# A change to a kernel

A Trainium2 kernel in raw Bass. Each change is traced through the code before it is run; then its result is given, and at the end why.

## The inputs

The reference program's inputs, by name, type and shape:

~~~text
x: float32 [6250, 128]
src: int32 [206250]
dst: int32 [206250]
edge_weight: float32 [206250]
L0_gnn_W: float32 [128, 128]
L0_gnn_W_gate: float32 [128, 1]
L0_gnn_b_gate: float32 [1]
L1_gnn_W: float32 [128, 128]
L1_gnn_b: float32 [128]
L2_gnn_W_msg: float32 [256, 128]
L2_gnn_b_msg: float32 [128]
L2_gnn_W_upd: float32 [256, 128]
L2_gnn_b_upd: float32 [128]
L3_gnn_hyperedge_weight: float32 [6250]
L3_gnn_W: float32 [128, 128]
L3_gnn_b: float32 [128]
L3_gnn_gamma: float32 [128]
L3_gnn_beta: float32 [128]
~~~

## The kernel

This version passes the check below. Parts that the changes do not touch are left out, as marked.

~~~python
from contextlib import ExitStack
import concourse.bass as bass
import numpy as np
from concourse import mybir
from concourse.bass import IndirectOffsetOnAxis
F32, I32, BF16, F16 = mybir.dt.float32, mybir.dt.int32, mybir.dt.bfloat16, mybir.dt.float16
ALU = mybir.AluOpType
ACT = mybir.ActivationFunctionType
AX = mybir.AxisListType
P = 128
NODES, EDGES = 6250, 206250
TILES = -(-NODES // P)
LAST = NODES - (TILES - 1) * P
WD = 2
WCOLS = WD * TILES
GROUPS = 25
# ... lines 17 to 21 left out
WEIGHTS = 2
HOT_SLOTS = 3
ALIGN = 16
SAMPLES = 102
RUN = ALIGN * SAMPLES
ROWS = P * SAMPLES
BLOCKS = P // ALIGN
FILLED = EDGES // RUN
NO_NODE = 16384
FITS = P // ALIGN - 1
LOW = 2048.0
TOGETHER = 4
# ... lines 34 to 39 stand in the diff
THREE = -(-TILES // 3)
PARTS = 2 * P + 2
EPS = 1e-5
SLOTS = 6
LAP = 2 * SLOTS
W_UP, H_UP = 256.0, 64.0
W_MAX, W0_MAX = 2.0, 4.0
SET = 7
FOURS = -(-TILES // 4)
HALVES = 2 * TILE_HOTS
FULL = TILES + TILES % 2
# ... lines 51 to 54 left out
TURN_UNITS = (2, 4, 6, 8, 9, 11, 13, 15)
TURNS = len(TURN_UNITS)
TURN_FIRST = TILES - TURNS
BY_DMA = (HALF_TILES[0], range(HALF_TILES[1].start, TURN_FIRST))
HOMES = (((0, 1), (2, 3)), ((4, 5), (0, 2)), ((1, 3), (4, 0)), ((5, 2), (1, 4)), ((3, 0), (5, 1)), ((2, 4), (3, 5)))
KEYS = 2 * P
# ... lines 61 to 80 left out
    part, at_ = divmod(2 * r, TURNS)
# ... lines 82 to 103 left out
def batch(m):
    return range(m * BATCH, min(m * BATCH + BATCH, GROUPS))
# ... lines 106 to 111 left out
class Chain:
    def __init__(self, eng, sem, start=0):
        self.eng, self.sem, self.start, self.n = eng, sem, start, 0
    def __call__(self, ins):
        self.n += 1
        ins.then_inc(self.sem, 1)
        self.eng.wait_ge(self.sem, self.start + self.n)
    def mark(self, ins):
        self.n += 1
        ins.then_inc(self.sem, 1)
        return self.start + self.n
    def wait(self, n):
        self.eng.wait_ge(self.sem, n)
def gnn_kernel(nc, x, src, dst, edge_weight, w0, wg0, bg0, w1, b1, wm, bm, wu, bu, hyper, w3, b3, gamma, beta, out):
    ctx = ExitStack()
    with ctx:
        sems = {}
        def s(name):
            if name not in sems:
                sems[name] = ctx.enter_context(nc.semaphore(name))
            return sems[name]
        place = [16512]
        def at(name, shape, dt, offset):
            size = int(np.prod(shape[1:])) * ESIZE[dt]
            return nc.alloc_sbuf_tensor_at(name, shape, dt, offset=offset), offset + -(-size // 32) * 32
        def keep(name, shape, dt):
            t, place[0] = at(name, shape, dt, place[0])
            return t
# ... lines 140 to 146 stand in the diff
        X = keep("X", [P, TILES, P], F32)
        ident = keep("ident", [P, P], F32)
        minus16 = keep("minus16", [P, P], F16)
        ident16 = keep("ident16", [P, P], F16)
        w0g = keep("w0g", [P, P + 1], F32)
# ... lines 152 to 159 left out
        stats = keep("stats", [P, TILES, 6], F32)
# ... lines 161 to 173 left out
        iota_c, o = at("iota_c", [P, TILES, WD, 2], F16, o)
        base1 = o
        hot_r, o = at("hot_r", [P, HOT_SLOTS, PAIRS, P, 2], F16, o)
        hot_c, o = at("hot_c", [P, HOT_SLOTS, PAIRS, 1 + WEIGHTS, WCOLS, 2], F16, o)
        stage, o = at("stage", [P, 2, PARTED, P], F16, o)
        wt_at = o
        wt, o = at("wt", [P, 6, WEIGHTS, len(HALF_TILES[1]), P], F16, o)
        g_in, o = at("g_in", [P, 4, 2 * P], F16, o)
# ... lines 182 to 191 stand in the diff
        wraw, r = at("wraw", [P, 7, P], F32, r)
        io_b, r = at("io_b", [P, P, 2], BF16, r)
        before, r = at("before", [P, P], F32, r)
        ones, r = at("ones", [P, P], F32, r)
        diff, r = at("diff", [P, P], I32, r)
        hrows, r = at("hrows", [P, P], F32, r)
# ... lines 198 to 215 stand in the diff
        hist, o = at("hist", [P, GROUPS], F32, o)
        tot, o = at("tot", [P, 3, GROUPS], F32, o)
        bad, o = at("bad", [P, 8], F32, o)
        first, o = at("first", [P, GROUPS], I32, o)
        basei, o = at("basei", [P, GROUPS], I32, o)
        basef, o = at("basef", [P, GROUPS], F32, o)
        gates, o = at("gates", [P, 3 * THREE], F32, o)
        pad_rows, o = at("pad_rows", [1, 2, PADDED - EDGES], I32, o)
# ... lines 224 to 227 left out
        a_turned, _ = at("a_turned", [P, SLOTS // 2, TILES, 2, P], F16, o)
# ... lines 229 to 241 left out
        acc, g = at("acc", [P, TILES, WIDE], F32, base0 + 60 * 1024)
        assert base0 + 60 * 1024 >= base0 + 32000 + TILES * P * 4 and g <= base0 + 2 * TILES * PARTS * 2 + SLOTS * FULL * P * 2
        rows_all, g = at("rows_all", [P, TILES, WIDE], F32, g)
# ... lines 245 to 254 left out
        OT, _ = at("OT", [P, TILES, P], F32, base0)
        ybig, _ = at("ybig", [P, 3, 4, P], F32, o2 - 2 * SET * P * 4)
        ps = ctx.enter_context(nc.psum_tensor("ps", [P, 8, 512], F32))
# ... lines 258 to 282 left out
        def _(sp):
            def run_in(to, of, over, done, nth):
                tail = P - P // 4
                sp.dma_start(to[0:tail, 0:RUN + over], bass.AP(of.tensor, 0, [[RUN, tail], [1, RUN + over]])).then_inc(s(done), 16)
                sp.wait_ge(s("run_pads"), nth)
                sp.dma_start(to[tail:FILLED, 0:RUN + over], bass.AP(of.tensor, tail * RUN, [[RUN, FILLED - tail], [1, RUN + over]])).then_inc(s(done), 16)
                sp.dma_start(to[FILLED:FILLED + 1, 0:EDGES - FILLED * RUN], vec(of[FILLED * RUN:EDGES])).then_inc(s(done), 16)
# ... lines 290 to 339 stand in the diff
                        sp.wait_ge(s(f"meta_in{n}"), 16)
                    for a, b in ((dst, dst_pad), (src, src_pad), (edge_weight.bitcast(I32), w_pad)):
                        sp.dma_start(b[0:EDGES].rearrange("(a b) -> a b", a=15), a.rearrange("(a b) -> a b", a=15)).then_inc(s("pad_in"), 16)
# ... lines 343 to 349 left out
                sp.wait_ge(s("g_stored"), 16 * SET)
                sp.wait_ge(s("meta_stored"), 32 * (BATCHES + 1))
                def hand_on(j, k, c):
                    b, pair = c % 2, pair_of(k, c)
                    if b:
                        sp.wait_ge(s("hot_ready"), j * TILE_HOTS + TILE_HOTS)
                        to = (c // 2 + 2) % 2
# ... lines 357 to 362 left out
                    def turn(a, done, turned):
                        part = slice(a * P, (a + 1) * P)
                        sp.wait_ge(s(done), (j + 1) * HALVES)
                        sp.dma_start(g_in[:, c % 4, part], slab(g_dram, j)[:, part]).then_inc(s(f"g_loaded{b}"), 16)
                        for half, tiles in enumerate(BY_DMA):
                            first = FULL + a * TILES + tiles.start
# ... lines 369 to 374 left out
                for a in range(WEIGHTS):
                    first = FULL + a * TILES + TURN_FIRST
# ... lines 377 to 423 left out
            for n in range(FOURS - 1):
                sp.wait_ge(s("x_out"), n + 1)
                sp.dma_start(out[n * 4 * P:(n + 1) * 4 * P].rearrange("(i p) f -> p i f", p=P), X[:, lot_tiles(n), :]).then_inc(s("out_stored"), 16)
            sp.wait_ge(s("x_out"), FOURS)
            sp.dma_start(out[(TILES - 1) * P:NODES], X[0:LAST, TILES - 1, :]).then_inc(s("out_stored"), 16)
            sp.wait_ge(s("out_stored"), 16 * FOURS)
        @block.gpsimd
        def _(pool):
            g = nc.gpsimd
            g.iota(io_b[:], pattern=[[1, P], [0, 2]], base=0, channel_multiplier=0, allow_small_or_imprecise_dtypes=True).then_inc(s("iotas"), 1)
            g.iota(diff[:], pattern=[[1, P]], base=0, channel_multiplier=-1).then_inc(s("iotas"), 1)
            g.iota(basei[:], pattern=[[-TILES * WD * P, GROUPS]], base=0, channel_multiplier=-TILES * WD).then_inc(s("iotas"), 1)
            g.memset(X[:, TILES - 1, :], 0.0).then_inc(s("x_zero"), 1)
            g.memset(hrows[:], 0.0).then_inc(s("x_zero"), 1)
            g.memset(cols[:, 5:6], EPS).then_inc(s("eps"), 1)
            g.memset(cols[:, 6:7], EPS / (LOW * LOW)).then_inc(s("eps"), 1)
            g.memset(pad_rows[0:1, 0, :], 0).then_inc(s("pads"), 1)
            g.memset(pad_rows[0:1, 1, :], NO_NODE).then_inc(s("pads"), 1)
            g.iota(iota_r[:], pattern=[[1, P], [0, 2]], base=0, channel_multiplier=0, allow_small_or_imprecise_dtypes=True).then_inc(s("iotas"), 1)
# ... lines 443 to 478 stand in the diff
                    pool.wait_ge(s("g_table"), 16 * (ph + 1))
                    with pool.Fori(0, CHUNKS):
                        pool.wait_ge(s("g_pick"), 1)
                        pool.sem_clear(s("g_pick"))
                        g.indirect_dma_start(out=picked[:], out_offset=None, in_=h_dram,
                                             in_offset=IndirectOffsetOnAxis(ap=pick[:, 0:1], axis=0)).then_inc(s(f"g_picked{ph}"), 16)
            branch(pool, layers)
        @block.tensor
        def _(pe):
            mm, tr = nc.tensor.matmul, nc.tensor.transpose
            pe.wait_ge(s("hot_samples"), 1)
# ... lines 490 to 504 stand in the diff
            mm(ps[:, 1, 2 * P:3 * P], wraw[:, 6], wraw[:, 3], start=True, stop=True).then_inc(s("w_ps"), 1)
            for j in range(TILES + 1):
# ... lines 507 to 511 left out
                if j >= 1:
                    t, lot = j - 1, (j - 1) // 3
                    pe.wait_ge(s("h0_copied"), t + 1)
# ... lines 515 to 521 stand in the diff
                with pe.Fori(0, CHUNKS) as c:
                    with pe.Fori(0, TILES) as j:
                        pe.wait_ge(s("g_hot"), (c + ph * CHUNKS) * TILES + j + 1)
                        mm(ps[:, 0, 0:WIDE], one_hot[:], picked[:], start=True, stop=True).then_inc(s("g_mm"), 1)
            def layers(general):
                def sum_some(n, cp, g, both=True):
# ... lines 528 to 531 left out
                    for i in tiles:
                        o = ps[:, 6 + e, (i - tiles.start) * P:(i - tiles.start + 1) * P]
                        for b in range(1 + both):
# ... lines 535 to 538 left out
                            last = mm(o, at_[:, 1], g_in[:, c % 4, 0:P], start=False, stop=True, skip_group_check=True)
# ... lines 540 to 543 left out
                def half_windows(j, b, c, u):
# ... lines 545 to 551 left out
                    if u in TURN_UNITS and later(j, 1):
                        part, first, _ = turned_block(TURN_UNITS.index(u))
                        pe.wait_ge(s("lo_done" if part else "hi_done"), j * HALVES)
                        for x in range(2):
                            last = tr(turn_room(bank + x), stage[:, 1 - b, FULL + part * TILES + first + x], ident16[:])
# ... lines 557 to 599 left out
                for ph in (1, 2, 3, 4):
# ... lines 601 to 611 left out
                    def step(j, k, c, ph=ph, moving=moving):
# ... lines 613 to 636 left out
                        if ph != 3 and on(j, 2):
# ... lines 638 to 642 left out
                            if ph == 1:
                                last = mm(o[:, 0:P], aggt[:, d % SLOTS, 0], w1t[:], start=True, stop=True)
                            elif ph == 2:
                                mm(o[:, 0:P], aggt[:, d % SLOTS, 0], w_s[:], start=True, stop=True)
                                last = mm(o[:, 0:2 * P], aggt[:, d % SLOTS, 1], w_h[:].rearrange("p a f -> p (a f)"), start=False, stop=True, skip_group_check=True)
                            else:
                                last = mm(o[:, 0:P], w3s[:], aggt[:, d % SLOTS, 0], start=True, stop=True)
# ... lines 650 to 658 left out
            for n in range(FOURS):
# ... lines 660 to 663 left out
                for i in range(tiles.stop - tiles.start):
                    last = tr(ps[:, 4 + n % 4, i * P:(i + 1) * P], ybig[:, n % 3, i], ident[:])
                last.then_inc(s("y_turned"), 1)
        @block.vector
        def _(dve):
            v = nc.vector
            tail = P - P // 4
            v.memset(dst_run[tail:P], NO_NODE).then_inc(s("run_pads"), 1)
            v.memset(w_run[tail:P], 0.0).then_inc(s("run_pads"), 1)
            v.memset(src_run[tail:P], 0).then_inc(s("run_pads"), 1)
            dve.wait_ge(s("iotas"), 3)
            v.tensor_scalar(ident[:], diff[:], 0, None, ALU.is_equal)
# ... lines 676 to 683 stand in the diff
            runs = dst_run[:, 0:RUN].rearrange("p (n a) -> p n a", a=ALIGN)[:, :, 0]
            v.tensor_scalar(smp[:, 0], runs, 1, P - 1, ALU.logical_shift_right, ALU.bitwise_and)
            ch(v.tensor_scalar(smp[:, 1], runs, 8, None, ALU.logical_shift_right))
            ch(v.tensor_copy(smpf[:], smp[:]))
            sample = lambda a, n: smpf[:, a].rearrange("p (f b) -> p f b", b=2).unsqueeze(2).to_broadcast([P, SAMPLES // 2, n, 2])
# ... lines 689 to 697 stand in the diff
                v.tensor_tensor(t49[:, 0], half(1), half(4), ALU.add)
                v.tensor_tensor(t49[:, 1], half(1), half(4), ALU.subtract)
                c(v.tensor_tensor(t49[:, 2], half(2), half(5), ALU.add))
                v.tensor_tensor(t49[:, 1], t49[:, 1], t49[:, 1], ALU.mult)
                c(v.tensor_scalar(t49[:, 2], t49[:, 2], 1.0 / P, EPS, ALU.mult, ALU.add))
                v.scalar_tensor_tensor(t49[:, 1], t49[:, 1], 0.25, t49[:, 2], ALU.mult, ALU.add).then_inc(s("var"), 1)
# ... lines 704 to 733 stand in the diff
            dve.wait_ge(s("w_ps"), 2)
            v.tensor_copy(w_s[:], ps[:, 1, 0:P])
            v.tensor_copy(w_h[:, 1], ps[:, 1, P:2 * P])
# ... lines 737 to 793 stand in the diff
            def degrees(c, scale=1.0):
                c(v.tensor_copy(indeg[:], extra[:, :, 0]))
                v.tensor_scalar(t49[:, 0], indeg[:], 1.0, None, ALU.max)
                c(v.tensor_scalar(t49[:, 1], indeg[:], 0.0, None, ALU.is_gt))
                c(v.reciprocal(t49[:, 2], t49[:, 0]))
                c(v.scalar_tensor_tensor(binv[:], t49[:, 2], scale, t49[:, 1], ALU.mult, ALU.mult))
            def general_sum(ph):
                to, of = (0, 1) if ph in (0, 4) else (1, 0)
                v.memset(acc[:], 0.0).then_inc(s("g_free"), 1)
# ... lines 803 to 820 left out
            def layers(general):
# ... lines 822 to 839 left out
                def add_some(n, g):
# ... lines 841 to 845 left out
                    v.scalar_tensor_tensor(xs, ps[:, 6 + e, 0:len(tiles) * P], 1.0 / (W_UP * H_UP), xs, ALU.mult, ALU.add).then_inc(s("added"), 1)
# ... lines 847 to 853 left out
                def row_stats(g):
                    dve.wait_ge(s("added"), SUMS * (GROUPS - 1) + g + 1)
                    for i in summed(g):
# ... lines 857 to 868 stand in the diff
                    dve.wait_ge(s("g_parts"), SET)
                    v.tensor_scalar(w_h[:], w_h[:], 1.0 / LOW, None, ALU.mult)
                    tiles_loop(dve, build, 0)
                    for g in range(SUMS - 2, SUMS):
                        add_some(GROUPS - 3, g)
                    for n in (GROUPS - 2, GROUPS - 1):
# ... lines 875 to 879 left out
                def split():
                    for c in range(SET):
                        dve.wait_ge(s("split_h"), c + 1)
                        tiles = slice(c * SET, (c + 1) * SET)
                        v.tensor_scalar(Ha[:, tiles, 0:P], hbig[:, c % 2], 1.0 / LOW, None, ALU.mult).then_inc(s("split_hi"), 1)
                        dve.wait_ge(s("split_hi"), c + 1)
                        v.scalar_tensor_tensor(Ha[:, tiles, P:2 * P], Ha[:, tiles, 0:P], -LOW, hbig[:, c % 2], ALU.mult, ALU.add).then_inc(s("h_ready1"), 1)
                def next_rows(ph, j, c):
                    at_ = lambda n: (j - n, (c - n) % SLOTS)
                    part = lambda to, t, a, z: to[:, t, a:z] if isinstance(t, int) else to[:, bass.ds(t, 1), a:z].rearrange("p a f -> p (a f)")
                    col = lambda to, t: to[:, t:t + 1] if isinstance(t, int) else to[:, bass.ds(t, 1)]
                    to = Hb if ph == 1 else Ha
# ... lines 892 to 901 left out
                    if on(j, 5):
                        t, z = at_(5)
                        dve.wait_ge(s("new_high"), t + 1 + (ph - 1) * TILES)
                        v.scalar_tensor_tensor(part(to, t, P, 2 * P), part(to, t, 0, P), -LOW, hnew[:, z, 0], ALU.mult, ALU.add).then_inc(s(f"h_ready{ph + 1}"), 1)
# ... lines 906 to 908 left out
                    if on(j, 4):
# ... lines 910 to 912 left out
                        v.scalar_tensor_tensor(col(nmr, t), mvs[:, z, 0:1], -1.0, col(rstd, t), ALU.mult, ALU.mult).then_inc(s("row_norm"), 1)
                e = Chain(dve, s("g_after")) if general else None
                for ph in (1, 2, 3, 4):
                    if ph == 1 or (general and ph < 4):
                        v.memset(t49[:], 0.0).then_inc(s("stats"), 1)
                        dve.wait_ge(s("stats"), ph + 1)
# ... lines 919 to 927 stand in the diff
                            dve.wait_ge(s("meta_in1"), 16 * (GROUPS // 2 + 1))
                            v.memset(Ha[:, :, 2 * P:2 * P + 1], 1.0)
                            v.memset(Ha[:, :, 2 * P + 1:PARTS], 0.0)
                            split()
                            c1 = Chain(dve, s("dve_b"))
                            c1(v.tensor_copy(Hb[:, :, 2 * P], hyp[:]))
                            c1(v.tensor_tensor(t49[:, 0], hyp[:], Hb[:, :, 2 * P], ALU.subtract))
                            c1(v.tensor_scalar(Hb[:, :, 2 * P + 1], t49[:, 0], LOW, None, ALU.mult))
                    if general:
# ... lines 937 to 940 left out
                        if ph == 3:
                            v.tensor_copy(rows_all[:, :, P], hyp[:])
                            v.tensor_tensor(rows_all[:, :, 0:P], acc[:, :, 0:P], binv[:].unsqueeze(2).to_broadcast([P, TILES, P]), ALU.mult).then_inc(s("g_rows_all"), 1)
# ... lines 944 to 950 left out
                    def step(j, k, c, ph=ph):
# ... lines 952 to 989 left out
                        if ph in (1, 2) and on(j, 2):
# ... lines 991 to 993 left out
                            if ph == 1:
                                v.tensor_tensor(row(X, t), row(X, t), o[:, 0:P], ALU.add).then_inc(s("upd_done1"), 1)
                                dve.wait_ge(s("upd_done1"), t + 1)
                                last = v.tensor_tensor(row(X, t), row(X, t), b1s[:], ALU.add)
                            else:
# ... lines 999 to 1004 left out
                                last = v.tensor_tensor(row(X, t), row(X, t), bus[:], ALU.add)
                            if general:
                                last.then_inc(s(f"dve_g{ph}"), 1)
                                dve.wait_ge(s(f"dve_g{ph}"), t + 1)
                                v.bn_stats(row(stats, t), row(X, t))
                            else:
                                last.then_inc(s("x_new"), 1)
# ... lines 1012 to 1014 left out
                        if ph == 4 and c % 2 and later(j, 5):
                            n = k * (SLOTS // 2) + (c - 5) // 2
                            dve.wait_ge(s("upd_done4"), j - 3)
                            pair = OT[:, 2 * n:2 * n + 2] if isinstance(n, int) else OT[:, bass.ds(n * 2, 2)]
# ... lines 1019 to 1025 stand in the diff
            for n in (GROUPS - 2, GROUPS - 1):
                last = v.bn_stats(stats[:, n], flat[:, 2 * n * P:min(2 * (n + 1) * P, NODES)])
            c2 = Chain(dve, s("dve_f"))
            c2(last)
            c2(v.bn_aggr(fin[:, 0:2], stats[:, 0:GROUPS].rearrange("p n s -> p (n s)")))
            v.tensor_scalar(fin[:, 2:3], fin[:, 1:2], EPS, None, ALU.add).then_inc(s("bvar"), 1)
# ... lines 1032 to 1035 left out
            v.tensor_tensor(fin[:, 7:8], cols[:, 3:4], fin[:, 6:7], ALU.subtract).then_inc(s("batch"), 1)
            for n in range(FOURS):
# ... lines 1038 to 1040 left out
                v.tensor_tensor(xs, xs, ps[:, 4 + n % 4, 0:(tiles.stop - tiles.start) * P], ALU.add).then_inc(s("x_out"), 1)
        @block.scalar
        def _(act):
            a = nc.scalar
            def std(ph, scale=1.0):
                act.wait_ge(s("var"), ph + 1)
                a.activation(t49[:, 1], t49[:, 1], ACT.Sqrt, scale=scale).then_inc(s("std"), 1)
                act.wait_ge(s("normed"), ph + 1)
            def relu_row(to, j):
                col = lambda t: t[:, j:j + 1] if isinstance(j, int) else t[:, bass.ds(j, 1)]
                return a.activation(to, row(X, j), ACT.Relu, bias=col(nmr), scale=col(rstd))
            for to, of in ((w0g[:, 0:P], w0), (w0g[:, P:P + 1], wg0), (w3s[:], w3), (w_h[:, 0], wu[0:P]),
                           (wraw[:, 0], w1), (wraw[:, 1], wm[0:P]), (wraw[:, 2], wm[P:2 * P]), (wraw[:, 3], wu[P:2 * P]),
                           (b1s[:], spread(b1, P)), (bus[:], spread(bu, P)), (cols[:, 4:5], spread(bg0, 1)),
                           (cols[:, 0:1], bm.rearrange("(a b) -> a b", b=1)), (cols[:, 1:2], b3.rearrange("(a b) -> a b", b=1)),
                           (cols[:, 2:3], gamma.rearrange("(a b) -> a b", b=1)), (cols[:, 3:4], beta.rearrange("(a b) -> a b", b=1))):
                act.dma_start(to, of).then_inc(s("weights_in"), 16)
# ... lines 1058 to 1065 stand in the diff
                if j < TILES:
                    if j >= SLOTS:
                        act.wait_ge(s("h0_turned"), j - (SLOTS - 1))
                    relu_row(hs0[:, j % SLOTS], j).then_inc(s("h0_row"), 1)
                if j >= 6:
                    t, lot = j - 6, (j - 6) // 3
                    if t % 3 == 0:
                        act.wait_ge(s("gated"), lot + 1)
                    o = ps[:, LOT_BANKS[lot % 3], (t % 3) * (P + 1):(t % 3 + 1) * (P + 1)]
                    a.activation(H0[:, t], o[:, 0:P], ACT.Copy, scale=gates[:, t:t + 1]).then_inc(s("h0_done"), 1)
                lot, part = divmod(j - 5, 3)
                if lot in range(THREE) and part == 0:
                    n = min(3, TILES - 3 * lot)
                    act.wait_ge(s("h0_mm"), 3 * lot + n)
                    o = ps[:, LOT_BANKS[lot % 3], 0:n * (P + 1)].rearrange("p (t f) -> p t f", t=n)
                    a.activation(gates[:, 3 * lot:3 * lot + n], o[:, :, P], ACT.Sigmoid, bias=cols[:, 4:5]).then_inc(s("gated"), 1)
# ... lines 1082 to 1197 left out
~~~

## The check

Each version is built for the chip and then run in the instruction-level simulator with its race detector on. The run must end, and the outputs must be finite and agree with the reference within bounds. A version can fail by a data race, a semaphore race, a deadlock, NaN or inf, wrong values, a read of memory that it has not written, or a refusal by the build. The simulator fills memory that was never written with NaN and refuses most reads of bytes that still belong to an earlier tile.

## Change 1, to the kernel above

~~~diff
--- before.py
+++ after.py
@@ -34,6 +34,10 @@
 WIDE = P + 2
 CHUNKS = -(-EDGES // P)
 PADDED = CHUNKS * P
+PLANES = 4
+CODE = 1.0 / 64.0
+RECORD = 5 * ALIGN // 2
+X_PARTS = (range(0, 13), range(13, 25), range(25, 37), range(37, TILES))
 BATCH = 5
 BATCHES = -(-GROUPS // BATCH)
 LOT_BANKS = (3, 6, 7)
@@ -140,7 +144,7 @@
         src_pad = nc.dram_tensor("src_pad", (PADDED,), I32).ap()
         dst_pad = nc.dram_tensor("dst_pad", (PADDED,), I32).ap()
         w_pad = nc.dram_tensor("w_pad", (PADDED,), I32).ap()
-        table = nc.dram_tensor("edge_table", (ROWS, 3 * ALIGN), I32).ap()
+        table = nc.dram_tensor("edge_table", (ROWS, RECORD), I32).ap()
         groups = nc.dram_tensor("edge_groups", (GROUPS + 1, P, GROUP_WORDS), F16).ap()
         by_source = nc.dram_tensor("counts_by_source", (FULL // 2, P, TILES, 2, P), F16).ap()
         g_dram = nc.dram_tensor("gated_parts", (TILES, P, 2 * P), F16).ap()
@@ -182,10 +186,10 @@
         assert o <= nc.sbuf_usable_end, o
         H0, o = at("H0", [P, TILES, P], F32, base1)
         assert o <= base0 + 60 * 1024
-        tab, r = at("tab", [P, SAMPLES, 3, ALIGN], I32, o)
+        tab, r = at("tab", [P, SAMPLES, RECORD], I32, o)
         hot_b, r = at("hot_b", [P, SAMPLES // 2, P, 2], BF16, r)
         hot_g, r = at("hot_g", [P, SAMPLES // 2, GROUPS, 2], BF16, r)
-        rec, _ = at("rec", [P, GROUPS, BLOCKS, 3, ALIGN], I32, o)
+        rec, _ = at("rec", [P, GROUPS, BLOCKS, RECORD], I32, o)
         assert _ <= r
         hs0, r = at("hs0", [P, SLOTS, P], F32, r)
         hts0, r = at("hts0", [P, SLOTS, P], F32, r)
@@ -198,18 +202,14 @@
         dst_run, r = at("dst_run", [P, RUN + 1], I32, r)
         assert r <= wt_at, (r, wt_at)
         G, o = at("G", [P, TILES, 2, P], F16, wt_at)
-        keys_b, o = at("keys_b", [P, 2, BATCH, KEYS], F16, o)
         weights_b, o = at("weights_b", [P, 2, BATCH, WEIGHTS * P], F16, o)
-        pre, r = at("pre", [P, BATCH, 2, P], F16, o)
-        pre_w, r = at("pre_w", [P, WEIGHTS, BATCH, P], F16, r)
-        turned_w, r = at("turned_w", [P, WEIGHTS, BATCH * P], F16, r)
-        code, r = at("code", [P, BATCH, P], F32, r)
+        src_low, _ = at("src_low", [P, RUN], I32, o)
+        pre, o = at("pre", [P, 2, BATCH, PLANES, P], F16, o)
+        src_high, _ = at("src_high", [P, RUN], I32, o)
+        turned, o = at("turned", [P, 2, BATCH, PLANES, P], F16, o)
         w_run, o = at("w_run", [P, RUN], F32, o)
         src_run, o = at("src_run", [P, RUN], I32, o)
-        assert r <= o
-        viol, _ = at("viol", [P, RUN], BF16, o)
-        ri, o = at("ri", [P, 2, BATCH, P], I32, o)
-        assert _ <= o
+        viol, o = at("viol", [P, RUN], BF16, o)
         smp, o = at("smp", [P, 2, SAMPLES], I32, o)
         smpf, o = at("smpf", [P, 2, SAMPLES], BF16, o)
         w_lim, o = at("w_lim", [P, 4], F32, o)
@@ -290,50 +290,49 @@
             run_in(dst_run, dst, 1, "dst_in", 1)
             run_in(w_run, edge_weight, 0, "w_in", 2)
             run_in(src_run, src, 0, "src_in", 3)
-            sp.dma_start(X[:, 0:TILES - 1, :], x[0:(TILES - 1) * P].rearrange("(i p) f -> p i f", p=P)).then_inc(s("x_in"), 16)
+            for c, part in enumerate(X_PARTS):
+                a, z = part.start, min(part.stop, TILES - 1)
+                sp.dma_start(X[:, a:z, :], x[a * P:z * P].rearrange("(i p) f -> p i f", p=P)).then_inc(s(f"x_in{c}"), 16)
             sp.wait_ge(s("x_zero"), 1)
-            sp.dma_start(X[0:LAST, TILES - 1, :], x[(TILES - 1) * P:NODES]).then_inc(s("x_in"), 16)
-            sp.wait_ge(s("tab_keys"), 1)
-            sp.wait_ge(s("tab_src"), 1)
-            sp.dma_start(table.rearrange("(p n) a -> p (n a)", p=P), tab[:].rearrange("p n a b -> p (n a b)")).then_inc(s("table_in"), 16)
+            sp.dma_start(X[0:LAST, TILES - 1, :], x[(TILES - 1) * P:NODES]).then_inc(s(f"x_in{len(X_PARTS) - 1}"), 16)
             def store_groups(m):
                 lot = batch(m)
                 sp.wait_ge(s("meta_w"), m + 1)
-                sp.wait_ge(s("keys_in"), 16 * (m + 1))
                 to = groups[lot.start:lot.stop].rearrange("n e x -> e n x")
-                sp.dma_start(to[:, :, 0:KEYS], keys_b[:, m % 2]).then_inc(s("meta_stored"), 16)
+                sp.dma_start(to[:, :, 0:KEYS], turned[:, m % 2, :, 0:2].rearrange("e n a q -> e n (a q)")).then_inc(s("meta_stored"), 16)
                 sp.dma_start(to[:, :, KEYS:], weights_b[:, m % 2]).then_inc(s("meta_stored"), 16)
             def turn_keys(m):
                 sp.wait_ge(s("pre"), m + 1)
                 if m >= 2:
                     sp.wait_ge(s("meta_stored"), 32 * (m - 1))
-                sp.dma_start_transpose(keys_b[:, m % 2].rearrange("e n (a x) -> e (n a) x", a=2),
-                                       pre[:].rearrange("q n a e -> q (n a e)")).then_inc(s("keys_in"), 16)
-                if m:
-                    store_groups(m - 1)
-                sp.dma_start_transpose(turned_w[:].rearrange("e a (n q) -> e (a n) q", q=P),
-                                       pre_w[:].rearrange("q a n e -> q (a n e)")).then_inc(s("weights_turned"), 16)
+                sp.dma_start_transpose(turned[:, m % 2].rearrange("e n a q -> e (n a) q"),
+                                       pre[:, m % 2].rearrange("q n a e -> q (n a e)")).then_inc(s(f"keys_in{m % 2}"), 16)
             def store_gated(c):
                 sp.wait_ge(s("g_parts"), c + 1)
                 tiles = slice(c * SET, (c + 1) * SET)
                 sp.dma_start(g_dram[tiles].rearrange("i p n -> p i n"), G[:, tiles].rearrange("p i a f -> p i (a f)")).then_inc(s("g_stored"), 16)
-            for m in range(3):
-                turn_keys(m)
+            turn_keys(0)
+            turn_keys(1)
+            store_groups(0)
             sp.wait_ge(s("meta_stored"), 32)
             for n in range(2):
                 sp.dma_start(meta[:, n], groups[n]).then_inc(s(f"meta_in{n}"), 16)
+            turn_keys(2)
+            store_groups(1)
             store_gated(0)
+            store_gated(1)
             turn_keys(3)
-            store_gated(1)
-            store_gated(2)
+            store_groups(2)
+            for c in range(2, 5):
+                store_gated(c)
             turn_keys(4)
-            for c in range(3, SET - 1):
-                store_gated(c)
-            store_groups(BATCHES - 1)
+            store_groups(3)
+            store_gated(5)
+            store_groups(4)
             spare = (BATCHES - 1) % 2
-            sp.dma_start(groups[GROUPS, :, 0:KEYS], keys_b[:, spare, 0]).then_inc(s("meta_stored"), 16)
+            sp.dma_start(groups[GROUPS, :, 0:KEYS], turned[:, spare, 0, 0:2].rearrange("e a q -> e (a q)")).then_inc(s("meta_stored"), 16)
             sp.dma_start(groups[GROUPS, :, KEYS:], weights_b[:, spare, 0]).then_inc(s("meta_stored"), 16)
-            store_gated(SET - 1)
+            store_gated(6)
             def layers(general):
                 if general:
                     for n in range(2):
@@ -443,36 +442,43 @@
             g.iota(iota_c[:], pattern=[[1, TILES], [TILES, WD], [0, 2]], base=0, channel_multiplier=0, allow_small_or_imprecise_dtypes=True).then_inc(s("iotas"), 1)
             pool.wait_ge(s("first_ready"), 1)
             pool.wait_ge(s("table_in"), 16)
-            for n in range(GROUPS):
-                g.indirect_dma_start(out=rec[:, n].rearrange("p k a b -> p (k a b)"), out_offset=None, in_=table,
-                                     in_offset=IndirectOffsetOnAxis(ap=first[:, n:n + 1], axis=0)).then_inc(s(f"rec_in{n // BATCH}"), 16)
+            def gather(m):
+                for n in batch(m):
+                    g.indirect_dma_start(out=rec[:, n].rearrange("p k a -> p (k a)"), out_offset=None, in_=table,
+                                         in_offset=IndirectOffsetOnAxis(ap=first[:, n:n + 1], axis=0)).then_inc(s(f"rec_in{m}"), 16)
             def interleave(m):
-                pool.wait_ge(s("weights_turned"), 16 * (m + 1))
+                pool.wait_ge(s(f"keys_in{m % 2}"), 16 * (m // 2 + 1))
                 if m >= 2:
                     pool.wait_ge(s("meta_stored"), 32 * (m - 1))
                 to = weights_b[:, m % 2].rearrange("p n (q a b) -> p a n q b", q=P // 2, b=2)
                 for a in range(WEIGHTS):
-                    last = g.tensor_copy(to[:, a], turned_w[:, a].rearrange("p (n q b) -> p n q b", n=BATCH, b=2))
+                    last = g.tensor_copy(to[:, a], turned[:, m % 2, :, 2 + a].rearrange("p n (q b) -> p n q b", b=2))
                 last.then_inc(s("meta_w"), 1)
             def high_parts(c):
                 pool.wait_ge(s("h0_done"), (c + 1) * SET)
                 g.tensor_copy(G[:, c * SET:(c + 1) * SET, 0], H0[:, c * SET:(c + 1) * SET]).then_inc(s("g_high"), 1)
+            gather(0)
+            gather(1)
+            high_parts(0)
+            gather(2)
             interleave(0)
+            high_parts(1)
+            high_parts(2)
+            gather(3)
             interleave(1)
-            high_parts(0)
-            high_parts(1)
+            high_parts(3)
+            gather(4)
             interleave(2)
-            high_parts(2)
+            high_parts(4)
+            high_parts(5)
             interleave(3)
-            high_parts(3)
-            high_parts(4)
+            high_parts(6)
             interleave(4)
-            high_parts(5)
-            high_parts(6)
             def layers(general):
                 if not general:
                     return
-                pool.wait_ge(s("keys_in"), 16 * BATCHES)
+                for b in range(2):
+                    pool.wait_ge(s(f"keys_in{b}"), 16 * ((BATCHES + 1 - b) // 2))
                 g.iota(gio[:], pattern=[[1, P]], base=0, channel_multiplier=0, allow_small_or_imprecise_dtypes=True)
                 g.iota(shift[:], pattern=[[-P, TILES]], base=0, channel_multiplier=0, allow_small_or_imprecise_dtypes=True).then_inc(s("g_iotas"), 1)
                 for ph in range(5):
@@ -490,15 +496,15 @@
             for f in range(SAMPLES):
                 last = mm(ps[:, 2, 0:GROUPS], hot_b[:, f // 2, :, f % 2], hot_g[:, f // 2, :, f % 2], start=f == 0, stop=f == SAMPLES - 1)
             last.then_inc(s("hist_ps"), 1)
+            pe.wait_ge(s("consts"), 1)
+            pe.wait_ge(s("hist"), 1)
+            mm(ps[:, 3, 0:GROUPS], before[:], hist[:], start=True, stop=True)
+            mm(ps[:, 3, 32:32 + GROUPS], ones[:], hist[:], start=True, stop=True).then_inc(s("hist_ps"), 1)
             pe.wait_ge(s("weights_in"), 16 * 17)
-            pe.wait_ge(s("consts"), 1)
             tr(ps[:, 0, 0:P], wraw[:, 0], ident[:])
             tr(ps[:, 0, P:2 * P], wraw[:, 1], ident[:])
             tr(ps[:, 0, 3 * P:4 * P], hrows[:], ident[:])
             tr(ps[:, 0, 2 * P:3 * P], wraw[:, 2], ident[:]).then_inc(s("w_ps"), 1)
-            pe.wait_ge(s("hist"), 1)
-            mm(ps[:, 3, 0:GROUPS], before[:], hist[:], start=True, stop=True)
-            mm(ps[:, 3, 32:32 + GROUPS], ones[:], hist[:], start=True, stop=True).then_inc(s("hist_ps"), 1)
             pe.wait_ge(s("w_t"), 1)
             mm(ps[:, 1, 0:P], wraw[:, 4], wraw[:, 3], start=True, stop=True)
             mm(ps[:, 1, P:2 * P], wraw[:, 5], wraw[:, 3], start=True, stop=True)
@@ -515,7 +521,7 @@
                     if lot >= 3 and t % 3 == 0:
                         pe.wait_ge(s("h0_done"), (lot - 2) * 3)
                     mm(ps[:, LOT_BANKS[lot % 3], (t % 3) * (P + 1):(t % 3 + 1) * (P + 1)], hts0[:, t % SLOTS], w0g[:], start=True, stop=True).then_inc(s("h0_mm"), 1)
-                if j == 7:
+                if j == 24:
                     pe.wait_ge(s("bad"), 1)
                     mm(ps[:, 0, 0:1], ones[:], bad[:, 7:8], start=True, stop=True).then_inc(s("bad_ps"), 1)
             def general_sum(ph):
@@ -676,8 +682,10 @@
             v.tensor_scalar(minus16[:], diff[:], 0, -1.0, ALU.is_equal, ALU.mult)
             v.tensor_scalar(ident16[:], diff[:], 0, None, ALU.is_equal)
             v.tensor_scalar(before[:], diff[:], 0, None, ALU.is_gt)
-            v.tensor_copy(basef[:], basei[:])
+            v.tensor_scalar(basef[:], basei[:], CODE, None, ALU.mult)
             v.memset(ones[:], 1.0).then_inc(s("consts"), 1)
+            dve.wait_ge(s("iotas"), 5)
+            v.tensor_scalar(iota_c[:], iota_c[:], CODE, None, ALU.mult)
             dve.wait_ge(s("consts"), 1)
             ch = Chain(dve, s("dve"))
             dve.wait_ge(s("dst_in"), 48)
@@ -689,9 +697,12 @@
             v.tensor_tensor(hot_g[:], io_b[:, 0:GROUPS].unsqueeze(1).to_broadcast([P, SAMPLES // 2, GROUPS, 2]), sample(1, GROUPS), ALU.is_equal)
             v.tensor_tensor(hot_b[:], io_b[:].unsqueeze(1).to_broadcast([P, SAMPLES // 2, P, 2]), sample(0, P), ALU.is_equal).then_inc(s("hot_samples"), 1)
             blocks = lambda t: t.rearrange("p (n b) -> p n b", b=ALIGN)
-            v.tensor_copy(tab[:, :, 1], blocks(dst_run[:, 0:RUN]))
-            dve.wait_ge(s("w_in"), 48)
-            v.tensor_copy(tab[:, :, 2].bitcast(F32), blocks(w_run[:])).then_inc(s("tab_keys"), 1)
+            dve.wait_ge(s("src_in"), 48)
+            v.tensor_scalar(src_low[:], src_run[:], P - 1, None, ALU.bitwise_and).then_inc(s("src_low"), 1)
+            ch(v.tensor_scalar(src_high[:], src_run[:], 7, None, ALU.logical_shift_right))
+            v.scalar_tensor_tensor(tab[:, :, 24:40].bitcast(F32), blocks(dst_run[:, 0:RUN]), float(TILES), blocks(src_high[:]), ALU.mult, ALU.add)
+            dve.wait_ge(s("tab_high"), 1)
+            v.scalar_tensor_tensor(tab[:, :, 16:24].bitcast(F16), blocks(w_run[:]), W_UP, tab[:, :, 8:16].bitcast(F16), ALU.mult, ALU.subtract).then_inc(s("tab_filled"), 1)
             def norm(ph):
                 c = Chain(dve, s("norm"), ph * 3)
                 half = lambda a: stats[:, :, a]
@@ -704,30 +715,27 @@
                 dve.wait_ge(s("std"), ph + 1)
                 c(v.reciprocal(rstd[:], t49[:, 1]))
                 v.scalar_tensor_tensor(nmr[:], t49[:, 0], -0.5, rstd[:], ALU.mult, ALU.mult).then_inc(s("normed"), 1)
-            v.tensor_tensor(viol[:], dst_run[:, 0:RUN], dst_run[:, 1:RUN + 1], ALU.is_gt)
-            v.tensor_reduce(w_lim[:, 0:1], w_run[:], AX.X, ALU.max)
-            ch(v.tensor_reduce(w_lim[:, 1:2], w_run[:], AX.X, ALU.min))
-            v.tensor_reduce(bad[:, 0:1], viol[:], AX.X, ALU.max)
-            dve.wait_ge(s("x_in"), 32)
-            for j in range(TILES):
-                last = v.bn_stats(stats[:, j], X[:, j])
-            last.then_inc(s("stats"), 1)
             dve.wait_ge(s("hist_ps"), 1)
             v.tensor_copy(hist[:], ps[:, 2, 0:GROUPS]).then_inc(s("hist"), 1)
+            dve.wait_ge(s("hist_ps"), 2)
+            ch(v.tensor_copy(tot[:, 0], ps[:, 3, 32:32 + GROUPS]))
+            ch(v.tensor_tensor_scan(tot[:, 1], ones[:, 0:GROUPS], tot[:, 0], 0.0, ALU.mult, ALU.add))
+            ch(v.tensor_tensor(tot[:, 2], tot[:, 1], tot[:, 0], ALU.subtract))
+            ch(v.tensor_tensor(tot[:, 1], tot[:, 2], ps[:, 3, 0:GROUPS], ALU.add))
+            v.tensor_scalar(first[:], tot[:, 1], -1.0, 0.0, ALU.add, ALU.max).then_inc(s("first_ready"), 1)
+            for c, part in enumerate(X_PARTS):
+                dve.wait_ge(s(f"x_in{c}"), 32 if c == len(X_PARTS) - 1 else 16)
+                for j in part:
+                    last = v.bn_stats(stats[:, j], X[:, j])
+            last.then_inc(s("stats"), 1)
             dve.wait_ge(s("weights_in"), 16 * 17)
             v.tensor_scalar(wraw[:, 6], ones[:], cols[:, 0:1], None, ALU.mult)
             dve.wait_ge(s("w_ps"), 1)
             v.tensor_copy(w1t[:], ps[:, 0, 0:P])
             v.tensor_copy(hyp[:], ps[:, 0, 3 * P:3 * P + TILES])
             v.tensor_copy(wraw[:, 4:6].rearrange("p a f -> p (a f)"), ps[:, 0, P:3 * P]).then_inc(s("w_t"), 1)
-            dve.wait_ge(s("hist_ps"), 2)
             v.tensor_reduce(w_lim[:, 2:3], w0g[:, 0:P], AX.X, ALU.max)
-            ch(v.tensor_copy(tot[:, 0], ps[:, 3, 32:32 + GROUPS]))
-            v.tensor_reduce(w_lim[:, 3:4], w0g[:, 0:P], AX.X, ALU.min)
-            ch(v.tensor_tensor_scan(tot[:, 1], ones[:, 0:GROUPS], tot[:, 0], 0.0, ALU.mult, ALU.add))
-            ch(v.tensor_tensor(tot[:, 2], tot[:, 1], tot[:, 0], ALU.subtract))
-            ch(v.tensor_tensor(tot[:, 1], tot[:, 2], ps[:, 3, 0:GROUPS], ALU.add))
-            v.tensor_scalar(first[:], tot[:, 1], -1.0, 0.0, ALU.add, ALU.max).then_inc(s("first_ready"), 1)
+            ch(v.tensor_reduce(w_lim[:, 3:4], w0g[:, 0:P], AX.X, ALU.min))
             dve.wait_ge(s("stats"), 1)
             norm(0)
             v.tensor_scalar(w0g[:, 0:P], w0g[:, 0:P], H_UP, None, ALU.mult)
@@ -737,57 +745,58 @@
             v.tensor_copy(bmu[:], ps[:, 1, 2 * P:3 * P])
             done = {}
             def limits(j):
-                if j == 1:
+                if j == 2:
+                    done["order"] = ch.mark(v.tensor_tensor(viol[:], dst_run[:, 0:RUN], dst_run[:, 1:RUN + 1], ALU.is_gt))
+                if j == 4:
+                    v.tensor_reduce(w_lim[:, 0:1], w_run[:], AX.X, ALU.max)
+                if j == 6:
+                    v.tensor_reduce(w_lim[:, 1:2], w_run[:], AX.X, ALU.min)
+                if j == 8:
+                    ch.wait(done["order"])
+                    v.tensor_reduce(bad[:, 0:1], viol[:], AX.X, ALU.max)
                     done["limits"] = ch.mark(v.tensor_reduce(bad[:, 6:7], hist[:], AX.X, ALU.max))
-                if j == 3:
+                if j == 14:
                     ch.wait(done["limits"])
                     v.tensor_scalar(bad[:, 1:2], bad[:, 6:7], float(FITS), None, ALU.is_gt)
                     v.tensor_scalar(bad[:, 2:3], w_lim[:, 0:1], W_MAX, None, ALU.is_gt)
                     v.tensor_scalar(bad[:, 3:4], w_lim[:, 1:2], -W_MAX, None, ALU.is_lt)
                     v.tensor_scalar(bad[:, 4:5], w_lim[:, 2:3], W0_MAX, None, ALU.is_gt)
                     done["tests"] = ch.mark(v.tensor_scalar(bad[:, 5:6], w_lim[:, 3:4], -W0_MAX, None, ALU.is_lt))
-                if j == 5:
+                if j == 16:
                     ch.wait(done["tests"])
                     v.tensor_reduce(bad[:, 7:8], bad[:, 0:6], AX.X, ALU.add).then_inc(s("bad"), 1)
-                if j == 10:
+                if j == 28:
                     dve.wait_ge(s("bad_ps"), 1)
                     v.tensor_copy(flag[:], ps[:, 0, 0:1]).then_inc(s("flag"), 1)
             def edge_keys(m, at_step):
                 lot, n = batch(m), len(batch(m))
-                field = lambda a: rec[:, lot.start:lot.stop, :, a]
-                four = lambda t: t.rearrange("p n (k b) -> p n k b", b=ALIGN)
+                plane = lambda a: rec[:, lot.start:lot.stop, :, a * 8:(a + 1) * 8].bitcast(F16)
+                to = lambda a: pre[:, m % 2, 0:n, a].rearrange("p n (k b) -> p n k b", b=ALIGN)
                 if at_step == 0:
                     dve.wait_ge(s(f"rec_in{m}"), 16 * n)
-                    v.tensor_scalar(four(ri[:, 0, 0:n]), field(0), P - 1, None, ALU.bitwise_and)
-                    done["src"] = ch.mark(v.tensor_scalar(four(ri[:, 1, 0:n]), field(0), 7, None, ALU.logical_shift_right))
+                    if m >= 2:
+                        dve.wait_ge(s(f"keys_in{m % 2}"), 16 * (m // 2))
+                    v.tensor_copy(to(0), plane(0))
+                    v.tensor_copy(to(2), plane(1))
                 if at_step == 1:
-                    ch.wait(done["src"])
-                    if m:
-                        dve.wait_ge(s("keys_in"), 16 * m)
-                    v.tensor_copy(pre[:, 0:n, 0], ri[:, 0, 0:n])
-                    done["codes"] = ch.mark(v.scalar_tensor_tensor(four(code[:, 0:n]), field(1), float(TILES), four(ri[:, 1, 0:n]), ALU.mult, ALU.add))
-                if at_step == 2:
-                    ch.wait(done["codes"])
-                    v.tensor_tensor(code[:, 0:n], code[:, 0:n], basef[:, lot.start:lot.stop].unsqueeze(2).to_broadcast([P, n, P]), ALU.add)
-                    if m:
-                        dve.wait_ge(s("weights_turned"), 16 * m)
-                    done["high"] = ch.mark(v.tensor_scalar(four(pre_w[:, 0]), field(2).bitcast(F32), W_UP, None, ALU.mult))
-                if at_step == 3:
-                    ch.wait(done["high"])
-                    v.scalar_tensor_tensor(four(pre_w[:, 1]), field(2).bitcast(F32), W_UP, four(pre_w[:, 0]), ALU.mult, ALU.subtract)
-                    v.tensor_scalar(pre[:, 0:n, 1], code[:, 0:n], -1.0, 255.0, ALU.max, ALU.min).then_inc(s("pre"), 1)
-            for j in range(TILES + SET + 3):
+                    v.tensor_copy(to(3), plane(2))
+                    for i, g in enumerate(lot):
+                        last = v.tensor_scalar(to(1)[:, i], rec[:, g, :, 24:40].bitcast(F32), CODE, basef[:, g:g + 1], ALU.mult, ALU.add)
+                    last.then_inc(s("pre"), 1)
+            keys_at = (10, 20, 33, 45, 57)
+            low_at = (19, 31, 32, 43, 51, 55, 59)
+            for j in range(max(keys_at[-1] + 1, low_at[-1]) + 1):
                 if j < TILES:
                     dve.wait_ge(s("h0_turned"), j + 1)
                     if j >= SLOTS:
                         dve.wait_ge(s("h0_mm"), j - (SLOTS - 1))
                     v.tensor_copy(hts0[:, j % SLOTS], ps[:, 4 + j % 2, 0:P]).then_inc(s("h0_copied"), 1)
                 limits(j)
-                m, at_step = divmod(j - 8, 8)
-                if m in range(BATCHES):
-                    edge_keys(m, at_step)
+                for m in range(BATCHES):
+                    if j - keys_at[m] in (0, 1):
+                        edge_keys(m, j - keys_at[m])
                 for c in range(SET):
-                    if j == max(30 + 3 * c, SET * c + SET + 8):
+                    if j == low_at[c]:
                         dve.wait_ge(s("g_high"), c + 1)
                         v.tensor_tensor(G[:, c * SET:(c + 1) * SET, 1], H0[:, c * SET:(c + 1) * SET], G[:, c * SET:(c + 1) * SET, 0], ALU.subtract).then_inc(s("g_parts"), 1)
             dve.wait_ge(s("iotas"), 5)
@@ -857,12 +866,12 @@
                         v.bn_stats(stats[:, i], X[:, i])
                 if general:
                     dve.wait_ge(s("g_iotas"), 1)
-                    v.memset(rows_all[:], 0.0).then_inc(s("g_zero"), 1)
-                    dve.wait_ge(s("g_zero"), 1)
+                    v.memset(rows_all[:], 0.0).then_inc(s("g_prep"), 1)
+                    dve.wait_ge(s("g_prep"), 1)
                     v.tensor_scalar(rows_all[:, :, 0:P], H0[:], 1.0 / H_UP, None, ALU.mult).then_inc(s("g_rows_all"), 1)
                     general_sum(0)
-                    v.tensor_tensor(X[:], X[:], acc[:, :, 0:P], ALU.add).then_inc(s("g_x"), 1)
-                    dve.wait_ge(s("g_x"), 1)
+                    v.tensor_tensor(X[:], X[:], acc[:, :, 0:P], ALU.add).then_inc(s("g_prep"), 1)
+                    dve.wait_ge(s("g_prep"), 2)
                     for j in range(TILES):
                         v.bn_stats(stats[:, j], X[:, j])
                 else:
@@ -919,9 +928,9 @@
                         norm(ph)
                         if general:
                             if ph == 1:
-                                v.memset(rows_all[:, :, P:P + 1], 1.0).then_inc(s("g_ones"), 1)
+                                v.memset(rows_all[:, :, P:P + 1], 1.0).then_inc(s("g_prep"), 1)
                             dve.wait_ge(s("g_h"), TILES * ph)
-                            dve.wait_ge(s("g_ones"), 1)
+                            dve.wait_ge(s("g_prep"), 3)
                             v.memset(small[:, 0, 6:7], 0.0).then_inc(s("g_rows_all"), 1)
                         else:
                             counts_stored(dve)
@@ -1019,7 +1028,7 @@
                             v.bn_stats(row(stats, n), pair.rearrange("p i n -> p (i n)"))
                     tiles_loop(dve, step, 2 if general or ph > 2 else 5)
                     if ph == 1 and not general:
-                        degrees(Chain(dve, s("dve_deg")), LOW)
+                        degrees(Chain(dve, s("dve_b"), c1.n), LOW)
             branch(dve, layers)
             dve.wait_ge(s("upd_done4"), TILES)
             flat = OT[:].rearrange("p i n -> p (i n)")
@@ -1058,8 +1067,12 @@
             act.wait_ge(s("x_zero"), 2)
             act.dma_start(hrows[0:TILES - 1, :], hyper[0:(TILES - 1) * P].rearrange("(i p) -> i p", p=P)).then_inc(s("weights_in"), 16)
             act.dma_start(hrows[TILES - 1:TILES, 0:LAST], vec(hyper[(TILES - 1) * P:NODES])).then_inc(s("weights_in"), 16)
-            act.wait_ge(s("src_in"), 48)
-            a.copy(tab[:, :, 0], src_run[:].rearrange("p (n b) -> p n b", b=ALIGN)).then_inc(s("tab_src"), 1)
+            act.wait_ge(s("w_in"), 48)
+            a.activation(tab[:, :, 8:16].bitcast(F16), w_run[:].rearrange("p (n b) -> p n b", b=ALIGN), ACT.Copy, scale=W_UP).then_inc(s("tab_high"), 1)
+            act.wait_ge(s("src_low"), 1)
+            a.copy(tab[:, :, 0:8].bitcast(F16), src_low[:].rearrange("p (n b) -> p n b", b=ALIGN)).then_inc(s("tab_filled"), 1)
+            act.wait_ge(s("tab_filled"), 2)
+            act.dma_start(table.rearrange("(p n) a -> p (n a)", p=P), tab[:].rearrange("p n a -> p (n a)")).then_inc(s("table_in"), 16)
             std(0)
             act.wait_ge(s("eps"), 2)
             for j in range(TILES + 6):
~~~

### Trace

1. Diff order.
- Constants: PLANES 4, CODE 1/64, RECORD 40 words, X_PARTS.
- `table`, `tab` and `rec` go from 48 to 40 words a block. `src_low` aliases `pre`; `src_high` aliases `turned`; `pre` and `turned` get two slots; `viol` is separate.
- SP: X loads in four parts on `x_in0..3`; one transpose per batch on `keys_in0/1`; new store order.
- Pool: gathers split by batch and mixed with `high_parts` and `interleave`.
- PE: `hist` matmuls moved up; `bad` at j == 24.
- DVE: `iota_c` and `basef` scaled; `tab` filled with finished fields; `first` earlier; `edge_keys` in two steps; new `keys_at` and `low_at`.
- General path: `g_prep` replaces three semaphores. `degrees` continues `dve_b`.
- ACT: fills two planes and issues the table DMA.

2. Space. `tab` = 102*40*4 = 16320, `hot_b` 26112, `hot_g` 5120: 47552. `rec` = 25*8*160 = 32000, so its assert holds, and the later `r` chain falls by 3264. From wt_at: G 25088, weights_b 5120, pre 10240, turned 10240, w_run and src_run 13056, viol 3264: 67008, against 53504 before. The printed small tensors add about 3072, giving 70080. `wt` takes 3072 bytes per tile of HALF_TILES[1]; its length is left out, about 24 for half of 49, so 73728. Nothing printed is exceeded; the left-out lines cannot be totalled.

3. Aliases. `src_low` takes 6528 of the 10240 bytes of `pre`. ACT's `a.copy` reads it, then increments `tab_filled`; the first `pre` write needs rec_in0, hence table_in, hence tab_filled 2. `src_high` is read before the DVE increment of `tab_filled`, and `turned` is written only after `pre`. `rec` lands over `tab` after table_in and over `hot_b` after first_ready, which follows hist_ps. All ordered.

4. Is the removed DVE wait on `w_in` missed? DVE reads `w_run` after `dve.wait_ge(s("tab_high"), 1)`, and ACT's increment follows its own w_in 48. The dependence passes through. DVE waits for tab_high after giving src_low, while ACT gives tab_high before waiting for src_low: no cycle. `tab_filled` has two producers, but its only wait is the total 2. The code-field write precedes the incremented DVE instruction on the same queue.

5. Values. The code field is dst*49 + (src >> 7), at most 16384*49+48 = 802864, exact in fp32. Times 1/64 it is about 12545, finite in fp16. The lowest `basef` is -(98*128*24 + 98*127)/64, about -4898. Can an unclamped value round onto a window column? Columns are k/64 with k 0..97; fp16 is exact for |k| to 2048 and beyond that stays outside. `iota_c` is scaled by the same factor after iotas 5, and 97/64 is exact. The `basef` scalar written before `consts` has many waited increments behind it, so the stale-scalar hazard that the Trainium skill describes in VectorE: DVE Perf Modes does not arise.

6. Planes. Record words 0:8, 8:16 and 16:24 go to planes 0, 2 and 3, and the code to plane 1. The transpose gives `[e, (n a), q]`; planes 0:2 become the keys and 2 + a the weights. The high weight is fp16(256w) and the low one its remainder, as before. Batches are always full: 25 = 5*5.

7. Semaphore counts. keys_in0 serves m = 0, 2, 4 (16, 32, 48); keys_in1 serves 1, 3. Can two transposes on one semaphore overlap, the fault that DMA: Bandwidth & Descriptors warns of? turn_keys(2) waits meta_stored 32, which follows meta_w 1 and so keys_in0 16; turn_keys(4) waits 96, after keys_in0 32. meta_stored: SP reaches 32 before issuing store 1, 64 before store 2, 96 before store 3, so Pool's waits of 32, 64, 96 cannot be met by partial later stores. The final 192 is the total. All transposes are on SP's single stream.

8. Slot reuse. `pre[m % 2]` at m = 2, 3, 4 waits 16, 16, 32 on its own parity: the transpose of m-2. `turned` and `weights_b` reuse wait for the stores of m-2, and each store follows the interleave through meta_w.

9. Deadlock, first trips. DVE j=10 needs gather(0), which needs first_ready and the ACT table DMA, both earlier. At j=19 g_high 1 needs h0_done 7; lot 2 needs h0_mm 9, DVE through j=8. PE at j=24 needs `bad`, given at DVE j=16; DVE j=28 needs bad_ps. At j=20 gather(1) precedes high_parts(0).

10. Middle and last. j=31 and 32 need high_parts(1), (2), behind interleave(0) (pre at j=11). h0_done 21 needs h0_mm 21. j=43 needs interleave(1) (pre at j=21) and h0_mm 30. j=45 needs gather(3), passed. j=51 needs interleave(2): turn 2 uses pre 3 from j=34. j=55 needs h0_mm 42. j=57 needs gather(4). j=59 needs interleave(3): turn 3 has pre 4 from j=46, meta_stored 64, and gated stores 0 and 1 from j=19 and 31. Turn 4 needs g_parts 5 (j=51) and pre 5 (j=58). No cycle.

11. PSUM. The histogram is in bank 2, totals in bank 3, transposes in bank 0. DVE finishes bank 3 before `first_ready`, and lot 0 writes bank 3 only after h0_copied 1. Bank 0 at j=24 was read before w_t. No bank meeting.

12. X parts are 0-12, 13-24, 25-36, 37-48; the last waits 32 for both DMAs. `viol`, `w_run` and `dst_run` reads end by j=8, in bytes no later tile shares before that. The j=14 tests wait on a mark issued after every `w_lim` reduce.

13. General path: g_prep is 1, 2, 3 from DVE alone, waited at 1, 2, 3. keys_in totals 48 and 32 match (6//2, 5//2). `c1.n` is 3, and `degrees` goes on from there. Could `meta` now load too early? It follows meta_stored 32 and pre 2; its address is left out. Semaphore names rise by one net (+3, +1, -2, -1); the total against the limit cannot be formed.

14. No fault is found. The riskiest access is DVE's `w_run` read without its own wait, closed by `dve.wait_ge(s("tab_high"), 1)` behind ACT's w_in 48; next is the long Pool/SP/DVE interleaving, which closes at every step. Remaining doubt lies in left-out placements. The forecast is a pass.

Verdict before the run: it passes the check (chance of passing: 80 in 100).

### Result

The version passed the check. It also gave the right result on a Trainium2 chip.

## Why change 1 passed

A near version produced NaN or inf:

~~~text
NonfiniteError: pre_98 has 8904 nonfinite elements, 2.71728515625%
~~~

From that version to this one:

~~~diff
--- before.py
+++ after.py
@@ -36,4 +36,5 @@
 PADDED = CHUNKS * P
 PLANES = 4
+CODE = 1.0 / 64.0
 RECORD = 5 * ALIGN // 2
 X_PARTS = (range(0, 13), range(13, 25), range(25, 37), range(37, TILES))
@@ -682,6 +683,8 @@
             v.tensor_scalar(ident16[:], diff[:], 0, None, ALU.is_equal)
             v.tensor_scalar(before[:], diff[:], 0, None, ALU.is_gt)
-            v.tensor_copy(basef[:], basei[:])
+            v.tensor_scalar(basef[:], basei[:], CODE, None, ALU.mult)
             v.memset(ones[:], 1.0).then_inc(s("consts"), 1)
+            dve.wait_ge(s("iotas"), 5)
+            v.tensor_scalar(iota_c[:], iota_c[:], CODE, None, ALU.mult)
             dve.wait_ge(s("consts"), 1)
             ch = Chain(dve, s("dve"))
@@ -778,6 +781,7 @@
                 if at_step == 1:
                     v.tensor_copy(to(3), plane(2))
-                    v.tensor_tensor(to(1), rec[:, lot.start:lot.stop, :, 24:40].bitcast(F32),
-                                    basef[:, lot.start:lot.stop].unsqueeze(2).unsqueeze(3).to_broadcast([P, n, BLOCKS, ALIGN]), ALU.add).then_inc(s("pre"), 1)
+                    for i, g in enumerate(lot):
+                        last = v.tensor_scalar(to(1)[:, i], rec[:, g, :, 24:40].bitcast(F32), CODE, basef[:, g:g + 1], ALU.mult, ALU.add)
+                    last.then_inc(s("pre"), 1)
             keys_at = (10, 20, 33, 45, 57)
             low_at = (19, 31, 32, 43, 51, 55, 59)
~~~

The riskiest spot is the key plane, which is now written straight into `pre`, an F16 tile. The old code clamped first, with `-1.0, 255.0, ALU.max, ALU.min`; that clamp is gone. A padding edge carries `NO_NODE`, and its source is 0, so its code is 16384*49 = 802816. The lowest `basef` before scaling is -(98*128*24 + 98*127) = -313502. The sum stays near 489000 or above, beyond fp16's largest finite value, 65504 (the number format's rule).

The near version added unscaled `basef` to that field and stopped with `pre_98 has 8904 nonfinite elements`. The printed 2.71728515625% makes the checked region 327680 elements, exactly one slot of `pre` (128*5*4*128). The elements are likely padding in the last group. There, 75 partitions have no node, and if each gathers from the last partly real block, each sees 118 pads, or 8850.

The passing lines multiply by `CODE`, so every code lies within about -4899 to 12545. `iota_c` is scaled by the same 1/64. Columns k/64 for k 0 to 97 are exact in fp16, and codes outside the window cannot round onto one, so the equality test still selects the same edges.

The reordered transposes and stores hold through the parity semaphores `keys_in0` and `keys_in1` and the `meta_stored` waits.

The trace in hindsight. The forecast was right. Step 5 decided it: it bounded the unclamped code at both ends, found it finite in fp16 and showed that the scaled columns stay exact. That is the fault the near version's message shows. Step 14 ranked the `w_run` read as riskiest instead, though the near run points to the key plane. Steps 7 to 10 recount correctly: `meta_stored` 32, 64, 96 and 192, parity waits 16, 16 and 32, and the DVE trips 31, 43, 51 and 59. Step 2 took about 24 tiles for `wt`, and steps 2 and 13 rested on left-out placements and the semaphore total; the clean build and passing run settle those doubts for this version.

To carry over. When a change drops a clamp before a write to fp16, bound the value at both ends with the padding sentinel included, and check that any new scale is applied equally to the values it is compared with and keeps them exact.
